# Decoder layer: self-attention, cross-attention and routed experts

A Trainium2 kernel in raw Bass, and a series of changes to it. Each change is traced through the code, then its result is given.

The kernel runs one decoder layer as a sequence of stages, each with its own `ExitStack` of SBUF tensors and its own block of five engine programs. The projection and query stages split queries and keys into BF16 parts and store them to scratch in two token halves, counted on `stacks.stored`. The attention stages load these parts, and for cross-attention the context's key parts, into stacked key and query buffers, and pass scores, maxima, sums and output work through three PSUM banks as numbered ring uses. The tensor engine counts a use on `filled` and the vector engine on `drained`, while `maxed`, `msplit`, `m_in`, `scored`, `exped` and `valued` order the softmax steps across engines. Key and value work for the cross-attention context is interleaved with self-attention, and the expert stage finishes the layer.

## The inputs

The reference program's inputs, by name, type and shape:

~~~text
x: float32 [8, 256, 128]
ctx_1024: float32 [8, 1601, 128]
fside_BxS2_0: float32 [8, 1601]
L0_attn_WQ_w: float32 [128, 128]
L0_attn_WQ_b: float32 [128]
L0_attn_WK_w: float32 [128, 128]
L0_attn_WK_b: float32 [128]
L0_attn_WV_w: float32 [128, 128]
L0_attn_WV_b: float32 [128]
L0_attn_Wo_w: float32 [128, 128]
L0_attn_Wo_b: float32 [128]
L0_xattn_wq: float32 [128, 128]
L0_xattn_bq: float32 [128]
L0_xattn_wk: float32 [128, 128]
L0_xattn_bk: float32 [128]
L0_xattn_wv: float32 [128, 128]
L0_xattn_bv: float32 [128]
L0_xattn_wo: float32 [128, 128]
L0_xattn_bo: float32 [128]
L0_ffn_gate_w: float32 [8, 128]
L0_ffn_w_gate: float32 [8, 128, 256]
L0_ffn_w_up: float32 [8, 128, 256]
L0_ffn_w_down: float32 [8, 256, 128]
~~~

## The kernel

This version passes the check below. Parts that the changes do not touch are left out, as marked.

~~~python
from contextlib import ExitStack
import numpy as np
import concourse.bass as bass
from concourse import mybir
F32 = mybir.dt.float32
BF16 = mybir.dt.bfloat16
ALU = mybir.AluOpType
ACT = mybir.ActivationFunctionType
AX = mybir.AxisListType
B, T, D, H = 8, 256, 128, 16
DK = D // H
S2 = 1601
E, F = 8, 256
N = B * T
P = 128
NT = N // P
TT = T // P
EPS = 1e-5
SCALE = DK ** -0.5
MASKED = -1e30
G = 4
GJ = 2 * G
KT = -(-S2 // P)
LAST = S2 - (KT - 1) * P
CH = 4
CW = [S2 // CH + (i < S2 % CH) for i in range(CH)]
CO = [sum(CW[:i]) for i in range(CH)]
VW = DK + 1
K_PART = [1, 2, 1, 2, 1, 3]
Q_PART = [1, 1, 2, 2, 3, 1]
NPROD = len(K_PART)
PROWS = NPROD * DK
MP = 3
KROWS = MP + PROWS
LOG_SHIFT = 20
CK = 512
NC = N // CK
CT = CK // P
def sems(nc, ctx, names):
    return [ctx.enter_context(nc.semaphore(n)) for n in names.split()]
class Context:
    STORES = NPROD + 1
    LOG_STEPS = 7
    def __init__(self, nc, ctx):
        def sb(name, shape, dt=F32):
            return ctx.enter_context(nc.sbuf_tensor("c_" + name, shape, dt))
# ... lines 47 to 54 left out
        (self.w_in, self.fw_in, self.ones_set, self.log_steps, self.whole, self.first, self.rested, self.second,
         self.third, self.stored_log, in0, in1, st0, st1) = sems(
            nc, ctx, "c_w_in c_fw_in c_ones_set c_log_steps c_whole c_first c_rested c_second c_third "
                     "c_stored_log c_ctx_in0 c_ctx_in1 c_stored0 c_stored1")
        self.ctx_in, self.stored = [in0, in1], [st0, st1]
    def load(self, sp, io, b, i):
        src = io["ctxT"][:, b * S2:(b + 1) * S2] if isinstance(b, int) else \
            io["ctxT"][:, bass.ds(b * S2, S2)]
        sp.dma_start(self.cx[i][:], src).then_inc(self.ctx_in[i], 16)
    def load_first(self, sp, io):
# ... lines 65 to 67 left out
        for i in range(2):
            self.load(sp, io, i, i)
            sp.sem_inc(self.stored[i], 16 * self.STORES)
    def store(self, sp, scr, b, i, drained, values_drained):
        one = slice(b, b + 1) if isinstance(b, int) else bass.ds(b, 1)
        ready = {1: self.first, 2: self.second, 3: self.third}
        for r in sorted(range(NPROD), key=lambda r: K_PART[r]):
            sp.wait_ge(ready[K_PART[r]], b + 1)
            sp.dma_start(scr["ks"][one, :, MP + DK * r:MP + DK * (r + 1), :, :]
                         .rearrange("o c r n k -> (o c) (r n) k"),
                         self.kp[i][K_PART[r] - 1][:]).then_inc(self.stored[i], 16)
        sp.wait_ge(drained, values_drained)
        sp.dma_start(scr["v"][one].rearrange("o p v -> (o p) v"),
                     self.vb[i][:].rearrange("p g t v -> p (g t v)")).then_inc(self.stored[i], 16)
    def store_log(self, sp, scr):
        sp.wait_ge(self.log_steps, self.LOG_STEPS)
# ... lines 84 to 107 left out
    def vector_values(self, dve, filled, drained, use, bank, i, half, c):
        if c == 0:
            dve.wait_ge(self.stored[i], 16 * self.STORES * (half + 1))
        dve.wait_ge(filled, use + 1)
        nt = min(CT, KT - CT * c)
# ... lines 113 to 122 left out
    def scalar_first(self, act, i, half, keys_drained, drained):
        act.wait_ge(drained, keys_drained)
        act.wait_ge(self.stored[i], 16 * self.STORES * (half + 1))
        act.copy(self.kp[i][0][:], self.keys[:]).then_inc(self.first, 1)
    def scalar_second(self, act, i, b):
# ... lines 128 to 162 left out
class Stacks:
    def __init__(self, nc, ctx, tag, slots, keys, queries):
        self.kb = [ctx.enter_context(nc.sbuf_tensor(f"{tag}_k{i}", keys, BF16)) for i in range(slots)]
        self.qb = [ctx.enter_context(nc.sbuf_tensor(f"{tag}_q{i}", queries, BF16)) for i in range(slots)]
        self.stored = sems(nc, ctx, f"{tag}_half_stored0 {tag}_half_stored1")
        self.filled = ctx.enter_context(nc.semaphore(f"{tag}_filled"))
        self.fills = 2 * slots
    def fill(self, dve):
        for k, q in zip(self.kb, self.qb):
            dve.memset(k[:], 1.0).then_inc(self.filled, 1)
            dve.memset(q[:], 0.0).then_inc(self.filled, 1)
def store_parts(sp, dst, part, parts, ready, half, stored):
    o = slice(half * N // 2, (half + 1) * N // 2)
    for r in sorted(range(NPROD), key=lambda r: parts[r]):
        sem, value = ready[parts[r] - 1]
        sp.wait_ge(sem, value)
        sp.dma_start(dst[:, DK * r:DK * (r + 1), :, o].rearrange("c r n t -> c (r n) t"),
                     part[parts[r] - 1][:, o]).then_inc(stored[half], 16)
class Norm:
    def __init__(self, nc, ctx, tag):
        self.st = ctx.enter_context(nc.sbuf_tensor(tag + "stats", [P, NT, 6], F32))
        self.mv = ctx.enter_context(nc.sbuf_tensor(tag + "meanvar", [P, NT, 2], F32))
        self.rs = ctx.enter_context(nc.sbuf_tensor(tag + "rstd", [P, NT, 2], F32))
        self.eps = ctx.enter_context(nc.sbuf_tensor(tag + "eps", [P, 1], F32))
# ... lines 187 to 214 left out
def self_projection_stage(nc, io, scr, banks, x, xn, xnT, v_all, bo, U, stacks, ident, identb, context):
    with ExitStack() as ctx:
        def sb(name, shape, dt=F32):
            return ctx.enter_context(nc.sbuf_tensor("p_" + name, shape, dt))
        names = ["q", "q_swap", "k", "k_swap"]
        w = {n: sb("w" + n, [D, D]) for n in names}
        bias = {n: sb("b" + n, [D, 1]) for n in names}
        wv, bv = sb("wv", [D, D]), sb("bv", [P, D])
        rot = {n: sb("rot" + n, [D, T]) for n in names}
        turned = [[sb(f"t{n}{i}", [D, CK]) for i in range(2)] for n in "qk"]
        part = [[sb(f"part{n}{j}", [D, N], BF16) for j in range(3)] for n in "qk"]
        rest = [sb(f"rest{n}", [D, CK]) for n in "qk"]
        nm = Norm(nc, ctx, "p_n_")
        (w_in, x_in, cst_in, proj, drained, whole, first, rest_s, second, third, ones_set) = sems(
            nc, ctx, "p_w_in p_x_in p_cst_in p_proj p_drained p_whole p_first p_rest p_second p_third "
                     "p_ones_set")
        NW = 4 * 3 + 3
        PC = 5
        with nc.Block() as block:
            @block.sync
            def _(sp):
                sp.dma_start(x[:], io["x"].rearrange("(t p) d -> p t d", p=P)).then_inc(x_in, 16)
                sp.dma_start(context.lw[:], io["weights"]).then_inc(context.fw_in, 16)
                sp.dma_start(ident[:], io["ident"]).then_inc(cst_in, 16)
                for n in names:
                    sp.dma_start(w[n][:], io["w_" + n]).then_inc(w_in, 16)
                    sp.dma_start(bias[n][:], io["b_" + n]).then_inc(w_in, 16)
                    sp.dma_start(rot[n][:], io["rot_" + n]).then_inc(w_in, 16)
                sp.dma_start(wv[:], io["swv"]).then_inc(w_in, 16)
                sp.dma_start(bv[:], io["sbv"]).then_inc(w_in, 16)
                sp.dma_start(bo[:], io["sbo"]).then_inc(w_in, 16)
                context.load_first(sp, io)
                for half in range(2):
                    ready = [(sem, 2 * NC // 2 * (half + 1)) for sem in (first, second, third)]
                    store_parts(sp, scr["qs_self"], part[0], Q_PART, ready, half, stacks.stored)
                    store_parts(sp, scr["ks_self"], part[1], K_PART, ready, half, stacks.stored)
                for half in range(2):
                    sp.wait_ge(stacks.stored[half], 16 * 2 * NPROD)
            @block.tensor
            def _(pe):
                pe.wait_ge(cst_in, 16)
                for c in range(NC):
                    norm_tensor(pe, nm, xn, ident, banks[5:7], c)
                    if c == 0:
                        pe.wait_ge(w_in, 16 * NW)
                    pe.wait_ge(nm.out, c + 1)
                    for i, n in enumerate(names):
                        if c:
                            pe.wait_ge(drained, PC * (c - 1) + i + 1)
                        pe.matmul(banks[i], w[n][:], xnT[:, c * CK:(c + 1) * CK],
                                  start=True, stop=True).then_inc(proj, 1)
                    if c:
                        pe.wait_ge(drained, PC * c)
                    for t in range(CT):
                        mm = pe.matmul(banks[4][:, t * D:(t + 1) * D],
                                       xnT[:, c * CK + t * P:c * CK + (t + 1) * P], wv[:],
                                       start=True, stop=True)
                    mm.then_inc(proj, 1)
            @block.scalar
            def _(act):
                context.scalar_log(act)
                norm_scalar_root(act, nm)
                norm_scalar_out(act, nm, banks[5:7], xnT, 0)
                for c in range(NC):
                    if c + 1 < NC:
                        norm_scalar_out(act, nm, banks[5:7], xnT, c + 1)
                    o = slice(c * CK, (c + 1) * CK)
                    for i in range(2):
                        act.wait_ge(whole, 2 * c + i + 1)
                        act.copy(part[i][0][:, o], turned[i][0][:]).then_inc(first, 1)
                    for i in range(2):
                        act.wait_ge(rest_s, 2 * c + i + 1)
                        act.copy(part[i][1][:, o], rest[i][:]).then_inc(second, 1)
            @block.gpsimd
            def _(pool):
                pool.memset(v_all[:], 1.0).then_inc(ones_set, 1)
                context.pool_log(pool)
            @block.vector
            def _(dve):
                stacks.fill(dve)
                dve.memset(U, 0.0)
                dve.wait_ge(x_in, 16)
# ... lines 297 to 370 left out
SU = 2 * G
SA = 12
SRING = SA + 1 + G + 2 + 2 * CH
# ... lines 374 to 399 left out
def self_attention_stage(nc, io, scr, ring, S4, U, x, v_all, bo, stacks, next_stacks, ident, identb, context):
    with ExitStack() as ctx:
        def sb(name, shape, dt=F32):
            return ctx.enter_context(nc.sbuf_tensor("s_" + name, shape, dt))
        kb, qb = stacks.kb, stacks.qb
        vv = [sb(f"v{i}", [P, TT, H, VW]) for i in range(2)]
        mask32 = sb("mask32", [P, 2, P])
# ... lines 407 to 419 left out
        m_in = [m0, m1]
        load_in = sems(nc, ctx, "s_load_in0 s_load_in1")
        values_in = sems(nc, ctx, "s_values_in0 s_values_in1")
        S = S4.rearrange("p (u c w) -> p u c w", u=2, c=2)
        MC = 2 * GJ * MP
        NL = 3
        def base(b, first):
            return SA + 1 if first else (b - 1) * SRING + SA + 1 + SRING - 3
        AFTER = base(B - 1, False) + SRING - SA - 1
        with nc.Block() as block:
            @block.sync
            def _(sp):
                sp.dma_start(mask32[:], io["masks"]).then_inc(w_in, 16)
                def load(b, s):
                    toks = slice(b * T, (b + 1) * T) if isinstance(b, int) else bass.ds(b * T, T)
                    sp.dma_start(kb[s][0:2 * PROWS, :, :],
                                 scr["ks_self"][:, :, :, toks].rearrange("c r n t -> (c r) n t"))\
                      .then_inc(load_in[s], 16)
                    for par in range(2):
                        sp.dma_start(qb[s][PROWS * par:PROWS * (par + 1), par, :, :],
                                     scr["qs_self"][par, :, :, toks]).then_inc(load_in[s], 16)
                    vsrc = v_all[:, TT * b:TT * (b + 1)] if isinstance(b, int) else \
                        v_all[:, bass.ds(b * TT, TT)]
                    sp.dma_start(vv[s][:].rearrange("p t h v -> p (t h v)"),
                                 vsrc.rearrange("p t h v -> p (t h v)")).then_inc(values_in[s], 16)
                def maxima_rows(use, s):
                    sp.wait_ge(drained, use + 1)
                    for par in range(2):
                        row = 2 * PROWS + MP * par
                        sp.dma_start(qb[s][row:row + MP, par, :, :].rearrange("p j q -> p (j q)"),
                                     mrows[MC * par:MC * (par + 1), :]).then_inc(m_in[s], 16)
                load(0, 0)
                load(1, 1)
                sp.dma_start(wo[:], io["swo"]).then_inc(wo_in, 16)
                maxima_rows(SA, 0)
                sp.wait_ge(next_stacks.filled, next_stacks.fills)
                for q in next_stacks.qb:
                    for par in range(2):
                        sp.dma_start(q[KROWS * par:KROWS * par + MP, par, :, :]
                                     .rearrange("p j q -> p (j q)"), next_stacks.kb[0][0:MP, 0, 0:2 * T])\
                          .then_inc(ones_in, 16)
                def batch(b, s, half, first, last):
                    if not first and not last:
                        sp.wait_ge(valued, SU * b)
                        load(b + 1, 1 - s)
                        context.load(sp, io, b + 1, 1 - s)
                    if not first:
                        context.store(sp, scr, b - 1, 1 - s, drained, base(b, False))
                    if last:
                        context.store_log(sp, scr)
                    n = base(b, first)
                    for u in range(SU):
                        for kind, a in self_ring(u, first, last):
                            if kind == "maxima":
                                maxima_rows(n, 1 - s)
                            n = n + 1
                over_pairs(sp, batch)
                context.store(sp, scr, B - 1, 1, drained, AFTER)
                sp.wait_ge(ones_in, 16 * 2 * G)
            @block.tensor
            def _(pe):
                pe.wait_ge(set_up, 3)
                def scores_rows(use, r, s, a, wait):
                    par, qt, gj, cnt = self_banks()[a]
                    if wait:
                        pe.wait_ge(drained, use - 2)
                    keys = (qt + 1) * P
                    rows = slice(0, 2 * PROWS)
                    for n in range(cnt):
                        pe.matmul(ring[r][:, n * keys:(n + 1) * keys],
                                  qb[s][rows, par, gj + n, qt * P:(qt + 1) * P],
                                  kb[s][rows, gj + n, 0:keys],
# ... lines 492 to 501 left out
                def values(n, u, s, gn):
# ... lines 503 to 513 left out
                    mm.then_inc(valued, 1)
                pe.wait_ge(load_in[0], 16 * NL)
                for a in range(SA):
                    scores_rows(a, a % 3, 0, a, a >= 3)
                turn_maxima(SA, SA % 3, 4)
                def batch(b, s, half, first, last):
                    n0, rb = b * SU, (SA + 1 if first else SA + 1 + SRING - 3)
                    use, k = base(b, first), 0
                    for u in range(SU):
                        g, kt = u // 2, u % 2
                        if u == 0:
                            pe.wait_ge(load_in[s], (half + 1) * 16 * NL)
                            pe.wait_ge(m_in[s], (half + 1) * 32)
                        if not (first and u < 2):
# ... lines 528 to 542 left out
                        for kind, a in self_ring(u, first, last):
                            r = (rb + k) % 3
                            if kind == "scores":
                                if a == 0:
                                    pe.wait_ge(load_in[1 - s], (half + (1 + s)) * 16 * NL)
                                scores_rows(use + k, r, 1 - s, a, True)
                            elif kind == "maxima":
                                turn_maxima(use + k, r, (b + 2) * 4)
# ... lines 551 to 579 left out
            def _(act):
                def evacuate(group, gn, wait):
                    act.wait_ge(valued, gn * 2 + 2)
                    if wait:
                        act.wait_ge(normed, gn - 1)
                    act.copy(ub[group % 2][:], U[:, 0:T]).then_inc(evac, 1)
                def batch(b, s, half, first, last):
                    for u in range(SU):
                        n = b * SU + u
                        act.wait_ge(scored, n + 1)
                        if not (first and u < 4):
                            act.wait_ge(valued, n - 3)
                        w = 2 * (T - (u % 2) * P)
                        act.activation(probs[:, u % 4, :, 0:w], S[:, u % 2, :, 0:w], ACT.Exp)\
                           .then_inc(exped, 1)
                        if u % 2 == 0 and not (first and u == 0):
                            group = u // 2 - 1
                            evacuate(group % G, b * G + group, not (first and u < 6))
                        if u == 2:
                            context.scalar_first(act, s, half, base(b, first) + (4 if first else 5), drained)
                        if u == 4:
                            context.scalar_second(act, s, b)
                over_pairs(act, batch)
                evacuate(G - 1, B * G - 1, True)
# ... lines 604 to 621 left out
                def batch(b, s, half, first, last):
                    context.pool_rest(pool, s, b, first)
                    n = base(b, first)
                    for u in range(SU):
                        for kind, a in self_ring(u, first, last):
                            n = n + 1
                            if kind == "scores" and a == SA - 1:
                                split(b + 1, n)
                    context.pool_third(pool, s, b)
# ... lines 631 to 670 left out
                                vector_turn(dve, filled, drained, use + k, a, ring[r], yT)
                            else:
                                vector_output(dve, filled, drained, use + k, a, ring[r], x, b - 1)
                            k += 1
                dve.wait_ge(biased, 1)
                over_pairs(dve, batch)
                vector_sums(dve, filled, normed, drained, AFTER, B * G - 1, G - 1, ring[AFTER % 3],
                            rec[(G - 1) % 2], y)
                n = AFTER + 1
                vector_turn(dve, filled, drained, n, range(TT), ring[n % 3], yT)
                vector_output(dve, filled, drained, n + 1, range(TT), ring[(n + 1) % 3], x, B - 1)
def query_stage(nc, io, scr, banks, x, xn, xnT, stacks, ident):
    with ExitStack() as ctx:
        def sb(name, shape, dt=F32):
            return ctx.enter_context(nc.sbuf_tensor("q_" + name, shape, dt))
        w, bias, sbias, bo = sb("w", [D, D]), sb("b", [D, 1]), sb("sb", [D, 1]), sb("bo", [P, D])
        whole = sb("whole", [D, N])
        part = [sb(f"part{j}", [D, N], BF16) for j in range(3)]
        rest = [sb(f"rest{i}", [D, CK]) for i in range(2)]
        nm = Norm(nc, ctx, "q_n_")
        (w_in, scaled, proj, first, whole_s, rest_s, second, third, biased) = sems(
            nc, ctx, "q_w_in q_scaled q_proj q_first q_whole q_rest q_second q_third q_biased")
        with nc.Block() as block:
            @block.sync
            def _(sp):
                for dst, src in ((w, io["xwq"]), (bias, io["xbq"]), (bo, io["xbo"])):
                    sp.dma_start(dst[:], src).then_inc(w_in, 16)
                for half in range(2):
                    ready = [(sem, NC // 2 * (half + 1)) for sem in (first, second, third)]
                    store_parts(sp, scr["qs"], part, Q_PART, ready, half, stacks.stored)
                for half in range(2):
                    sp.wait_ge(stacks.stored[half], 16 * NPROD)
            @block.tensor
            def _(pe):
                for c in range(NC):
                    norm_tensor(pe, nm, xn, ident, banks[5:7], c)
                    if c == 0:
                        pe.wait_ge(w_in, 48)
                    pe.wait_ge(nm.out, c + 1)
                    pe.matmul(banks[c], w[:], xnT[:, c * CK:(c + 1) * CK],
                              start=True, stop=True).then_inc(proj, 1)
            @block.scalar
            def _(act):
                norm_scalar_root(act, nm)
                norm_scalar_out(act, nm, banks[5:7], xnT, 0)
                for c in range(NC):
                    if c + 1 < NC:
                        norm_scalar_out(act, nm, banks[5:7], xnT, c + 1)
                    o = slice(c * CK, (c + 1) * CK)
                    act.wait_ge(whole_s, c + 1)
                    act.copy(part[0][:, o], whole[:, o]).then_inc(first, 1)
                    act.wait_ge(rest_s, c + 1)
                    act.copy(part[1][:, o], rest[c % 2][:]).then_inc(second, 1)
            @block.gpsimd
            def _(pool):
                pool.wait_ge(nm.ready, NT)
                pool.wait_ge(w_in, 48)
                pool.tensor_tensor(x[:], x[:], bo[:].unsqueeze(1).broadcast_to([P, NT, D]), ALU.add)\
                    .then_inc(biased, 1)
            @block.vector
            def _(dve):
                norm_vector(dve, nm, x, xn)
                dve.wait_ge(w_in, 48)
                dve.tensor_scalar(sbias[:], bias[:], SCALE, None, ALU.mult).then_inc(scaled, 1)
                dve.wait_ge(scaled, 1)
                for c in range(NC):
                    o = slice(c * CK, (c + 1) * CK)
                    dve.wait_ge(proj, c + 1)
                    dve.tensor_scalar(whole[:, o], banks[c], SCALE, sbias[:], ALU.mult, ALU.add)\
                       .then_inc(whole_s, 1)
                    dve.wait_ge(first, c + 1)
                    dve.tensor_tensor(rest[c % 2][:], whole[:, o], part[0][:, o], ALU.subtract)\
                       .then_inc(rest_s, 1)
                    dve.wait_ge(second, c + 1)
                    dve.tensor_tensor(part[2][:, o], rest[c % 2][:], part[1][:, o], ALU.subtract)\
                       .then_inc(third, 1)
XA = 2 * 2 * TT * CH
NG = B * G
def cross_banks():
    return [(j, qt, c, par) for j in range(2) for qt in range(TT) for c in range(CH) for par in range(2)]
def cross_ring(g, kt, first, last):
# ... lines 752 to 758 left out
    if not (last and g >= G - 2):
        jobs += [("scores", a) for a in range(XA * kt // KT, XA * (kt + 1) // KT)]
    return jobs
def cross_uses(first, last):
    return sum(len(cross_ring(g, kt, first, last)) for g in range(G) for kt in range(KT))
def over_batches(eng, batch):
    batch(0, True, False)
    with eng.Fori(1, B - 1) as b:
        batch(b, False, False)
    batch(B - 1, False, True)
def cross_attention_stage(nc, io, scr, ring, S4, U, x, stacks, ident, identb, context):
    with ExitStack() as ctx:
        def sb(name, shape, dt=F32):
            return ctx.enter_context(nc.sbuf_tensor("x_" + name, shape, dt))
        kb, qb = stacks.kb, stacks.qb
        vv = [sb(f"v{i}", [P, KT, 4, VW]) for i in range(G)]
        wo = sb("wo", [D, D])
        probs = sb("probs", [P, 4, 2, 2 * T])
        pmax = sb("pmax", [P, 2, 2 * TT, CH])
        nmax, nrest, zero = (sb(n, [P, 2, 2 * TT]) for n in ("nmax", "nrest", "zero"))
        mparts = sb("mparts", [P, 2, MP, 2 * TT], BF16)
        mrows = sb("mrows", [4 * MP * TT, P], BF16)
        ub = [sb(f"u{i}", [P, T]) for i in range(2)]
        rec = [sb(f"rec{i}", [P, TT, 4]) for i in range(2)]
        y = sb("y", [P, TT, D])
        yT = sb("yT", [D, TT, P])
        (w_in, set_up, filled, drained, maxed, scored, exped, valued, evac, normed, msplit) = sems(
            nc, ctx, "x_w_in x_set_up x_ring_filled x_ring_drained x_maxed x_scored x_exped x_valued "
                     "x_evac x_normed x_msplit")
        m_in = sems(nc, ctx, "x_max_in0 x_max_in1 x_max_in2 x_max_in3")
        load_in = sems(nc, ctx, "x_load_in0 x_load_in1 x_load_in2 x_load_in3")
        S = S4.rearrange("p (u c w) -> p u c w", u=2, c=2)
        MC = 2 * TT * MP
        NL = 4
        UNITS = G * KT
        PRO = 2 * XA + 1
        U0, UM, UL = cross_uses(True, False), cross_uses(False, False), cross_uses(False, True)
        assert UM % 3 == 0
        def base(b, first):
            return PRO if first else (b - 1) * UM + PRO + U0
        def start_bank(first):
            return PRO if first else PRO + U0
        AFTER = PRO + U0 + (B - 2) * UM + UL
        with nc.Block() as block:
            @block.sync
            def _(sp):
                for i in range(2):
                    sp.wait_ge(context.stored[i], 16 * context.STORES * (B // 2 + 1))
                sp.wait_ge(context.stored_log, 16 * 2 * MP)
                def load(b, g):
                    one = slice(b, b + 1) if isinstance(b, int) else bass.ds(b, 1)
                    toks = slice(b * T, (b + 1) * T) if isinstance(b, int) else bass.ds(b * T, T)
                    sp.dma_start(kb[g][0:2 * KROWS, :, :],
                                 scr["ks"][one, :, :, 2 * g:2 * g + 2, :]
                                 .rearrange("o c r j k -> (o c r) j k")).then_inc(load_in[g], 16)
                    for par in range(2):
                        sp.dma_start(qb[g][KROWS * par + MP:KROWS * (par + 1), par, :, :],
                                     scr["qs"][par, :, 2 * g:2 * g + 2, toks])\
                          .then_inc(load_in[g], 16)
                    sp.dma_start(vv[g][:].rearrange("p t h v -> p (t h v)"),
                                 scr["v"][one, :, g * KT * 4 * VW:(g + 1) * KT * 4 * VW]
                                 .rearrange("o p v -> (o p) v")).then_inc(load_in[g], 16)
                def maxima_rows(use, g):
                    sp.wait_ge(drained, use + 1)
                    for par in range(2):
                        row = 2 * KROWS + MP * par
                        sp.dma_start(qb[g][row:row + MP, par, :, :].rearrange("p j q -> p (j q)"),
                                     mrows[MC * par:MC * (par + 1), :]).then_inc(m_in[g], 16)
                for g in range(G):
                    load(0, g)
                sp.dma_start(wo[:], io["xwo"]).then_inc(w_in, 16)
                maxima_rows(XA, 0)
                def batch(b, first, last):
                    n = base(b, first)
                    for g in range(G):
                        if not (first and g == 0) and not (last and g > 0):
                            sp.wait_ge(valued, b * UNITS + g * KT)
                            load(b if g == 0 else b + 1, (g - 1) % G)
                        for kt in range(KT):
                            for kind, a in cross_ring(g, kt, first, last):
                                if kind == "maxima":
                                    maxima_rows(n, (g + 1) % G)
                                n = n + 1
                over_batches(sp, batch)
            @block.tensor
            def _(pe):
                def scores_rows(use, r, g, a, wait):
                    j, qt, c, par = cross_banks()[a]
                    if wait:
                        pe.wait_ge(drained, use - 2)
                    rows = slice(0, 2 * KROWS)
                    pe.matmul(ring[r][:, 0:CW[c]], qb[g][rows, par, j, qt * P:(qt + 1) * P],
                              kb[g][rows, j, CO[c]:CO[c] + CW[c]], start=True, stop=True)\
                      .then_inc(filled, 1)
                def turn_maxima(use, r, groups):
                    pe.wait_ge(msplit, groups * 4)
                    pe.wait_ge(drained, use - 2)
                    pe.transpose(ring[r][:].bitcast(BF16)[0:2 * MC, 0:P],
                                 mparts[:].rearrange("p c m n -> p (c m n)"), identb[:])\
                      .then_inc(filled, 1)
                def values(n, g, kt, groups):
                    pe.wait_ge(exped, n + 1)
                    if kt == 0 and groups is not None:
                        pe.wait_ge(evac, groups)
                    m = P if kt < KT - 1 else LAST
                    for par in range(2):
                        for j in range(2):
                            t = 2 * j + par
                            mm = pe.matmul(U[32 * t:32 * t + VW, 0:T], vv[g][0:m, kt, t, :],
                                           probs[0:m, (g * KT + kt) % 4, j, par * T:(par + 1) * T],
                                           start=(kt == 0), stop=(kt == KT - 1), skip_group_check=True)
                    mm.then_inc(valued, 1)
                pe.wait_ge(load_in[0], 16 * NL)
                for a in range(XA):
                    scores_rows(a, a % 3, 0, a, a >= 3)
                turn_maxima(XA, XA % 3, 1)
                pe.wait_ge(load_in[1], 16 * NL)
                for a in range(XA):
                    scores_rows(XA + 1 + a, (XA + 1 + a) % 3, 1, a, True)
                def batch(b, first, last):
                    use, k = base(b, first), 0
                    for g in range(G):
                        pe.wait_ge(m_in[g], (b + 1) * 32)
                        for kt in range(KT):
                            u = g * KT + kt
                            if not (first and u < 2):
                                pe.wait_ge(exped, b * UNITS + u - 1)
                            m = P if kt < KT - 1 else LAST
                            rows = slice(0, 2 * (KROWS + MP))
                            for j in range(2):
                                mm = pe.matmul(S[0:m, u % 2, j, :], kb[g][rows, j, kt * P:kt * P + m],
                                               qb[g][rows, :, j, :], start=True, stop=True)
                            mm.then_inc(scored, 1)
                            for kind, a in cross_ring(g, kt, first, last):
                                r = (start_bank(first) + k) % 3
                                if kind == "scores":
                                    if a == 0:
                                        pe.wait_ge(load_in[(g + 2) % G],
                                                   (b + 1 + (g + 2) // G) * (16 * NL))
                                    scores_rows(use + k, r, (g + 2) % G, a, True)
                                elif kind == "maxima":
                                    turn_maxima(use + k, r, b * G + g + 2)
                                elif kind == "sums":
                                    last_sums = use + k
                                    tensor_sums(pe, filled, evac, drained, use + k, ring[r],
                                                ub[(g - 1) % 2], b * G + g, ident)
                                elif kind == "turn":
                                    turned = use + k
                                    tensor_turn(pe, filled, drained, use + k, last_sums, a, ring[r], y,
# ... lines 908 to 926 left out
            def _(act):
                def evacuate(g, units, groups):
                    act.wait_ge(valued, units)
                    if groups is not None:
                        act.wait_ge(normed, groups)
                    act.copy(ub[g % 2][:], U[:, 0:T]).then_inc(evac, 1)
                def batch(b, first, last):
                    for u in range(UNITS):
                        g, kt = divmod(u, KT)
                        m = P if kt < KT - 1 else LAST
                        act.wait_ge(scored, b * UNITS + u + 1)
                        if not (first and u < 4):
                            act.wait_ge(valued, b * UNITS + u - 3)
                        act.activation(probs[0:m, u % 4, :, :], S[0:m, u % 2, :, :], ACT.Exp)\
                           .then_inc(exped, 1)
                        if kt == 0 and not (first and g == 0):
                            evacuate((g - 1) % G, b * UNITS + u, None if first and g < 3 else b * G + g - 2)
                over_batches(act, batch)
                evacuate(G - 1, B * UNITS, NG - 2)
            @block.gpsimd
            def _(pool):
                def split(groups):
                    pool.wait_ge(maxed, groups + 1)
                    pool.tensor_tensor(mparts[:, :, 0, :], nmax[:], zero[:], ALU.add).then_inc(msplit, 1)
                    pool.wait_ge(msplit, groups * 4 + 1)
                    pool.tensor_tensor(nrest[:], nmax[:], mparts[:, :, 0, :], ALU.subtract)\
                        .then_inc(msplit, 1)
                    pool.wait_ge(msplit, groups * 4 + 2)
                    pool.tensor_tensor(mparts[:, :, 1, :], nrest[:], zero[:], ALU.add).then_inc(msplit, 1)
                    pool.wait_ge(msplit, groups * 4 + 3)
                    pool.tensor_tensor(mparts[:, :, 2, :], nrest[:], mparts[:, :, 1, :], ALU.subtract)\
                        .then_inc(msplit, 1)
                pool.memset(zero[:], 0.0).then_inc(set_up, 1)
                pool.wait_ge(set_up, 1)
                split(0)
                split(1)
                with pool.Fori(2, NG) as group:
                    split(group)
            @block.vector
            def _(dve):
                def row_max(use, r, a, groups):
# ... lines 968 to 971 left out
                    dve.tensor_reduce(pmax[:, par, 2 * j + qt, c:c + 1], ring[r][:, 0:CW[c]], AX.X,
                                      ALU.max).then_inc(drained, 1)
                    if a == XA - 1:
                        dve.wait_ge(drained, use + 1)
                        dve.tensor_reduce(nmax[:], pmax[:], AX.X, ALU.max, negate=True)\
                           .then_inc(maxed, 1)
                def maxima_out(use, r, last_slot, loads):
# ... lines 979 to 981 left out
                    dve.tensor_copy(mrows[:], ring[r][:].bitcast(BF16)[0:2 * MC, 0:P])\
                       .then_inc(drained, 1)
                for a in range(XA):
                    row_max(a, a % 3, a, None)
                maxima_out(XA, XA % 3, 0, None)
                for a in range(XA):
                    row_max(XA + 1 + a, (XA + 1 + a) % 3, a, 1)
                def batch(b, first, last):
                    use, k = base(b, first), 0
                    for g in range(G):
                        for kt in range(KT):
                            for kind, a in cross_ring(g, kt, first, last):
                                r = (start_bank(first) + k) % 3
                                if kind == "scores":
                                    row_max(use + k, r, a, b * G + g + 2)
                                elif kind == "maxima":
                                    maxima_out(use + k, r, g, b + 1)
                                elif kind == "sums":
                                    pg = (g - 1) % G
                                    vector_sums(dve, filled, normed, drained, use + k, b * G + g - 1,
                                                pg, ring[r], rec[pg % 2], y)
                                elif kind == "turn":
                                    vector_turn(dve, filled, drained, use + k, a, ring[r], yT)
                                else:
                                    vector_output(dve, filled, drained, use + k, a, ring[r], x, b - 1)
                                k += 1
# ... lines 1008 to 1013 left out
FT = F // P
HU = E * FT
def expert_stage(nc, io, scr, banks, x, xn, xnT, ident, out):
    with ExitStack() as ctx:
        def sb(name, shape, dt=F32):
            return ctx.enter_context(nc.sbuf_tensor("e_" + name, shape, dt))
# ... lines 1020 to 1037 left out
        def tiles(a, c):
            return a[:, CT * c:CT * (c + 1), :] if isinstance(c, int) else a[:, bass.ds(c * CT, CT), :]
# ... lines 1040 to 1043 left out
            def _(sp):
                for dst, src in ((wr, io["wr"]), (rank, io["rank"]), (wg, io["wg"]), (wu, io["wu"]),
                                 (wd, io["wd"])):
                    sp.dma_start(dst[:], src).then_inc(w_in, 16)
                for c in range(NC):
                    o = slice(c * CK, (c + 1) * CK)
                    sp.wait_ge(cw_out, c + 1)
                    sp.dma_start(scr["cw"][:, o], cwT[:, o]).then_inc(cw_st, 16)
                    sp.wait_ge(cw_st, 16 * (c + 1))
                    sp.dma_start(cwb[:, :, o], scr["cw"][:, o].partition_broadcast(P))\
                      .then_inc(cw_in[c], 16)
                def store(c):
                    sp.wait_ge(added, c + 1)
                    dst = out[c * CK:(c + 1) * CK, :] if isinstance(c, int) else out[bass.ds(c * CK, CK), :]
                    sp.dma_start(dst.rearrange("(t p) d -> p t d", p=P), tiles(res, c))\
                      .then_inc(stored_out, 16)
                with sp.Fori(0, NC) as c:
                    store(c)
                sp.wait_ge(stored_out, 16 * NC)
# ... lines 1063 to 1141 left out
            def _(pool):
                def piece(c, first):
                    for e in range(E):
                        if not (first and e < 2):
                            pool.wait_ge(up, 2 * FT * (c * E + e - 1))
                        o = slice(c * CK, (c + 1) * CK)
                        pool.tensor_tensor(xc[e % 2][:], xnT[:, o], cwb[:, e, o], ALU.mult)\
                            .then_inc(scaled, 1)
                for c in range(NC):
                    pool.wait_ge(cw_in[c], 16)
                    piece(c, c == 0)
# ... lines 1153 to 1208 left out
RSTEPS = 22
def decoder_layer(nc, io, out):
    with ExitStack() as ctx:
        def sb(name, shape, dt=F32):
            return ctx.enter_context(nc.sbuf_tensor(name, shape, dt))
        def scratch(name, shape, dt):
            return nc.dram_tensor(name, shape, dt, kind="Internal").ap()
# ... lines 1216 to 1227 left out
        S4 = ctx.enter_context(nc.psum_tensor("S4", [P, 4 * 512], F32))
        ring = [ctx.enter_context(nc.psum_tensor(f"ring{i}", [P, 512], F32)) for i in range(3)]
        U = ctx.enter_context(nc.psum_tensor("U", [P, 512], F32))
# ... lines 1231 to 1246 left out
    def row(b):
        return np.broadcast_to(b, (P, D))
# ... lines 1249 to 1278 left out
def kernel(**inputs):
# ... lines 1280 to 1283 left out
    for name, a in _layouts({k: np.asarray(v) for k, v in inputs.items()}).items():
        a = np.ascontiguousarray(a)
        arrays[f"in_{name}"] = a
        io[name] = nc.dram_tensor(f"in_{name}", a.shape, mybir.dt.from_np(a.dtype),
                                  kind="ExternalInput").ap()
    out = nc.dram_tensor("out", [N, D], F32, kind="ExternalOutput").ap()
# ... lines 1290 to 1293 left out
~~~

## The check

Each version is built for the chip and then run in the instruction-level simulator with its race detector on. The run must end, and the outputs must be finite and agree with the reference within bounds. A version can fail by a data race (a PSUM bank conflict among them), a semaphore race, a deadlock, NaN or inf, wrong values, a read of memory that it has not written, or a refusal by the build. The simulator fills memory that was never written with NaN and refuses most reads of bytes that still belong to an earlier tile.

## Change 1, to the kernel above

~~~diff
--- before.py
+++ after.py
@@ -791,7 +791,7 @@
         MC = 2 * TT * MP
         NL = 4
         UNITS = G * KT
-        PRO = 2 * XA + 1
+        PRO = XA + 1
         U0, UM, UL = cross_uses(True, False), cross_uses(False, False), cross_uses(False, True)
         assert UM % 3 == 0
         def base(b, first):
@@ -872,9 +872,6 @@
                 for a in range(XA):
                     scores_rows(a, a % 3, 0, a, a >= 3)
                 turn_maxima(XA, XA % 3, 1)
-                pe.wait_ge(load_in[1], 16 * NL)
-                for a in range(XA):
-                    scores_rows(XA + 1 + a, (XA + 1 + a) % 3, 1, a, True)
                 def batch(b, first, last):
                     use, k = base(b, first), 0
                     for g in range(G):
~~~

The change removes the tensor engine's prologue scores for group 1 in `cross_attention_stage`, with their wait on `load_in[1]`, and sets `PRO` to `XA + 1`. Two things are to be checked: whether every ring use that the vector engine's prologue waits for through `filled` is issued by the tensor engine, and whether the `PRO`-based use numbers and ring banks agree on all engines.

`XA` is 2 * 2 * 2 * 4 = 32. Before `batch` the tensor engine now fills uses 0 to 32, which are 32 scores and one `turn_maxima`. The vector engine's prologue still runs `row_max(XA + 1 + a, ...)` for 32 values of `a`, uses 33 to 64, so it needs `filled` at 65.

`base(0, True)` is 33 on sync, tensor and vector. The tensor engine's batch therefore fills uses 33 onward in the banks that the vector prologue reads, but with group 2's scores.

At g = 1, `pe.wait_ge(m_in[g], (b + 1) * 32)` needs a maxima job during g = 0. Scores are appended by `jobs +=`, numbers 29 to 31 at kt = 12, and batch 0 has no earlier group to sum, so no more than 33 + 29 = 62 fills precede that job. There `turn_maxima` waits for `msplit` 8. `split(0)` gave 4, and `split(1)` waits for `maxed` 2, which the vector engine raises only after use 64, at `filled` 65. Tensor waits for pool, pool for vector, vector for tensor. Taking group 2's scores as group 1's is a second fault, but the circle closes first.

Verdict: it deadlocks.

Result: the version deadlocked.

~~~text
DeadlockException: Deadlock detected!
simulate(): machine quiescent with 23 timeline(s) still parked — deadlock:
  core 0 I-2823: parked on SemWait { wait: SyncWait { sync_type: semaphore, id: 172, ant_name: Some("x_ring_drained"), wait_mode: sem_ge_imm, wait_value: Some(36), wait_reg: None }, receive_overhead_ns: 0 }
  core 0 I-3073: parked on SemWait { wait: SyncWait { sync_type: semaphore, id: 179, ant_name: Some("x_msplit"), wait_mode: sem_ge_imm, wait_value: Some(8), wait_reg: None }, receive_overhead_ns: 12 }
  core 0 I-5516: parked on SemWait { wait: SyncWait { sync_type: semaphore, id: 174, ant_name: Some("x_scored"), wait_mode: sem_ge_imm, wait_value: Some(3), wait_reg: None }, receive_overhead_ns: 8 }
[cut]
~~~

## Change 2, to the kernel above

~~~diff
--- before.py
+++ after.py
@@ -248,8 +248,6 @@
                     ready = [(sem, 2 * NC // 2 * (half + 1)) for sem in (first, second, third)]
                     store_parts(sp, scr["qs_self"], part[0], Q_PART, ready, half, stacks.stored)
                     store_parts(sp, scr["ks_self"], part[1], K_PART, ready, half, stacks.stored)
-                for half in range(2):
-                    sp.wait_ge(stacks.stored[half], 16 * 2 * NPROD)
             @block.tensor
             def _(pe):
                 pe.wait_ge(cst_in, 16)
@@ -448,6 +446,8 @@
                         row = 2 * PROWS + MP * par
                         sp.dma_start(qb[s][row:row + MP, par, :, :].rearrange("p j q -> p (j q)"),
                                      mrows[MC * par:MC * (par + 1), :]).then_inc(m_in[s], 16)
+                per_half = 16 * 2 * NPROD
+                sp.wait_ge(stacks.stored[0], per_half)
                 load(0, 0)
                 load(1, 1)
                 sp.dma_start(wo[:], io["swo"]).then_inc(wo_in, 16)
@@ -458,6 +458,7 @@
                         sp.dma_start(q[KROWS * par:KROWS * par + MP, par, :, :]
                                      .rearrange("p j q -> p (j q)"), next_stacks.kb[0][0:MP, 0, 0:2 * T])\
                           .then_inc(ones_in, 16)
+                sp.wait_ge(stacks.stored[1], per_half)
                 def batch(b, s, half, first, last):
                     if not first and not last:
                         sp.wait_ge(valued, SU * b)
@@ -698,8 +699,6 @@
                 for half in range(2):
                     ready = [(sem, NC // 2 * (half + 1)) for sem in (first, second, third)]
                     store_parts(sp, scr["qs"], part, Q_PART, ready, half, stacks.stored)
-                for half in range(2):
-                    sp.wait_ge(stacks.stored[half], 16 * NPROD)
             @block.tensor
             def _(pe):
                 for c in range(NC):
@@ -824,10 +823,12 @@
                         row = 2 * KROWS + MP * par
                         sp.dma_start(qb[g][row:row + MP, par, :, :].rearrange("p j q -> p (j q)"),
                                      mrows[MC * par:MC * (par + 1), :]).then_inc(m_in[g], 16)
+                sp.wait_ge(stacks.stored[0], 16 * NPROD)
                 for g in range(G):
                     load(0, g)
                 sp.dma_start(wo[:], io["xwo"]).then_inc(w_in, 16)
                 maxima_rows(XA, 0)
+                sp.wait_ge(stacks.stored[1], 16 * NPROD)
                 def batch(b, first, last):
                     n = base(b, first)
                     for g in range(G):
~~~

The change moves the waits on `stacks.stored` from the ends of `self_projection_stage` and `query_stage` into the sync programs of the two attention stages. Two things are to be checked: whether each load of `qs_self`, `ks_self` and `qs` follows the wait covering its half, and whether the stores have finished reading both stages' `part` buffers before later tensors are written over that memory.

Each half covers 1024 tokens and gets 12 stores in the projection, 192 counts, which is `per_half`. `load(0, 0)` and `load(1, 1)` read tokens 0 to 511 behind the wait on `stacks.stored[0]`, and the loads inside `batch` stand behind `stacks.stored[1]`. The cross stage has the same order with 96 counts. The scratch loads are covered.

`part` belongs to the `ExitStack` of `self_projection_stage`, so its memory is free again when that function returns. Counted in order of allocation, `part[1][2]` runs from about byte 36000 to about 40000 of that stage's memory in each partition. The attention stage takes `next_stacks`, which the projection does not; made in between, its four key buffers of 2 * 1601 and four query buffers of 4 * 256 BF16 values lift the level by about 33900 bytes. The two `vv` then end at about 36200, where `mask32` begins, inside `part[1][2]`. The last key store of a half reads that buffer, since `K_PART[5]` is 3. The sync program opens with `sp.dma_start(mask32[:], io["masks"])`, ahead of both new waits.

That store's destination has a slowest dimension of 2, so it runs on two DMA engines; the mask load has 128 partitions and runs on sixteen. The Trainium skill's DMA page says that nothing orders DMAs across engines. The mask can overwrite key parts still to be read: a data race.

Verdict: it fails with a data race.

Result: the version failed with a data race.

~~~text
RaceCondition: Single-core race (core 0)
WRITE(s_mask32) without proper synchronization with prior op READ(p_partk2) that updates s_half_stored0 to 192, but this WRITE only waited on s_half_stored0 >= 0. Both are SDMA packets (numbered per (queue, engine) ring, over the whole run, in the order their producers registered them): prior is packets on HWDGE queue of SP (qSPDynamicHW) engines 0,1 (#35 on engine 0); current is packets on HWDGE queue of SP (qSPDynamicHW) engines 0,1,2,3,4,5,6,7,8,9,10,11,12,13,14,15 (#48 on engine 0): the two DMAs spray these bytes over their engines differently (or the simulator does not know which engine m [cut]
[cut]
~~~

## Change 3, to the kernel above

~~~diff
--- before.py
+++ after.py
@@ -448,6 +448,8 @@
                         row = 2 * PROWS + MP * par
                         sp.dma_start(qb[s][row:row + MP, par, :, :].rearrange("p j q -> p (j q)"),
                                      mrows[MC * par:MC * (par + 1), :]).then_inc(m_in[s], 16)
+                per_half = 16 * 2 * NPROD
+                sp.wait_ge(stacks.stored[0], per_half)
                 load(0, 0)
                 load(1, 1)
                 sp.dma_start(wo[:], io["swo"]).then_inc(wo_in, 16)
@@ -458,6 +460,7 @@
                         sp.dma_start(q[KROWS * par:KROWS * par + MP, par, :, :]
                                      .rearrange("p j q -> p (j q)"), next_stacks.kb[0][0:MP, 0, 0:2 * T])\
                           .then_inc(ones_in, 16)
+                sp.wait_ge(stacks.stored[1], per_half)
                 def batch(b, s, half, first, last):
                     if not first and not last:
                         sp.wait_ge(valued, SU * b)
@@ -698,8 +701,6 @@
                 for half in range(2):
                     ready = [(sem, NC // 2 * (half + 1)) for sem in (first, second, third)]
                     store_parts(sp, scr["qs"], part, Q_PART, ready, half, stacks.stored)
-                for half in range(2):
-                    sp.wait_ge(stacks.stored[half], 16 * NPROD)
             @block.tensor
             def _(pe):
                 for c in range(NC):
@@ -824,10 +825,12 @@
                         row = 2 * KROWS + MP * par
                         sp.dma_start(qb[g][row:row + MP, par, :, :].rearrange("p j q -> p (j q)"),
                                      mrows[MC * par:MC * (par + 1), :]).then_inc(m_in[g], 16)
+                sp.wait_ge(stacks.stored[0], 16 * NPROD)
                 for g in range(G):
                     load(0, g)
                 sp.dma_start(wo[:], io["xwo"]).then_inc(w_in, 16)
                 maxima_rows(XA, 0)
+                sp.wait_ge(stacks.stored[1], 16 * NPROD)
                 def batch(b, first, last):
                     n = base(b, first)
                     for g in range(G):
~~~

The change removes the waits on `stacks.stored` that end `query_stage`, and adds waits on each half to the sync programs of both attention stages. Two things are to be checked: whether the stores to `scr["qs"]` have finished reading `query_stage`'s `part` before `cross_attention_stage` writes tensors in that memory, and whether every load of `scr["qs"]` follows the wait for its half.

`store_parts` queues twelve stores of `part`, six per half, before the cross stage's first sync instruction. Each has a destination whose slowest dimension is 2, so it uses two DMA engines. Per partition, `w`, `b`, `sb`, `bo` and `whole` take about 9300 bytes, and `part` runs from there to about 21600. The cross stage takes in only objects that `self_attention_stage` already had, so its tensors start at the same level: `vv` and `wo` end at about 8100, `probs` at about 24400, and `zero` and the others lie above. The tensor over `part` is `probs`.

The scalar engine writes `probs` after `scored`, which the tensor engine raises after `pe.wait_ge(load_in[0], 16 * NL)`. The `vv` load has 128 partitions and uses all sixteen engines. By the Trainium skill's DMA page each increment lands only after that engine's earlier writes, so all twelve stores have read `part` by then.

`load(0, g)` reads tokens 0 to 255 behind `stacks.stored[0]` at 96, and the loads in `batch` follow the wait for half 1. The self-attention waits ask for 192, which the projection's own closing waits have already met.

Verdict: it passes the check.

Result: the version passed the check.
